# A change to a kernel

A Trainium2 kernel in raw Bass. Each change is traced through the code before it is run; then its result is given, and at the end why.

## The inputs

From the reference program:

~~~python
kernel_name = 'mk_adaln_attn_ffn_d1_seqx_r8_b8c92d'
~~~

The reference program's inputs, by name, type and shape:

~~~text
x: float32 [128, 32, 512]
cond_128: float32 [128, 128]
fside_S_0: float32 [32]
L0_cond_W0: float32 [128, 128]
L0_cond_b0: float32 [128]
L0_cond_W1: float32 [128, 128]
L0_cond_b1: float32 [128]
L0_cond_W2: float32 [128, 8]
L0_cond_b2: float32 [8]
L0_cond_weight: float32 [8, 32, 32, 1]
L0_cond_bias_k: float32 [8, 32]
L0_attn_in_proj_w: float32 [10304, 512]
L0_attn_conv_weight: float32 [6144, 4]
L0_attn_conv_bias: float32 [6144]
L0_attn_dt_bias: float32 [64]
L0_attn_A_log: float32 [64]
L0_attn_D: float32 [64]
L0_attn_norm_weight: float32 [4096]
L0_attn_out_proj_w: float32 [512, 4096]
L0_cond2_weight: float32 [32, 8, 9]
L0_cond2_c_weight: float32 [32, 128]
L0_ffn_qweight: int32 [8, 512, 16]
L0_ffn_lut4: float32 [512, 16]
L0_ffn_lut8: float32 [512, 256]
L0_ffn_bias: float32 [512]
~~~

## The kernel

This version passes the check below. Parts that the changes do not touch are left out, as marked.

~~~python
from contextlib import ExitStack
import concourse.bass as bass
from concourse import mybir
F32 = mybir.dt.float32
F32R = mybir.dt.float32r
I32 = mybir.dt.int32
U8 = mybir.dt.uint8
ALU = mybir.AluOpType
ACT = mybir.ActivationFunctionType
AX = mybir.AxisListType
ds = bass.ds
P = 128
NB, L, DM = 128, 32, 512
TOK = NB * L
BLK = 512
NBLK = TOK // BLK
TT = BLK // P
BT = P // L
KC = DM // P
H, HP, NS, G = 64, 64, 128, 8
INNER = H * HP
GN = G * NS
CONV = INNER + 2 * GN
HG = H // G
GI = INNER // G
CT = GI // P
TAPS = 4
EPS = 1e-5
NEXP = 8
NCODE = 256
OT = DM // P
NIT = G * NBLK
NW4, NW8 = 15, 17
NLOW = 16
# ... lines 35 to 43 left out
LOGA_CAP = 85.0
PASSES = ((0, 0), (0, 1), (1, 0))
NCV = 2 + CT
NPJ_ALL = NCV + CT
NWC = NCV + CT + KC
SEGB = TT * HG * L // 512
NSTAGE = 4
PREP = 8
NLD, NLD2 = 10, 4
TOP = 163808
LINE = 512
NEARLY = 9
RAW_AT = TOP - 4 * (TOK + 2 * TT * DM)
WT_BYTES = 4 * NPJ_ALL * 2 * DM
HT_BYTES = 4 * 2 * KC * BLK
# ... lines 59 to 63 left out
PROJ_BANK = (0, 1, 2, 0, 1, 2, 0, 1, 2, 0)
class Shared:
    pass
class Places:
    def __init__(self, nc, at, end):
        self.nc, self.at, self.end = nc, at, end
    def take(self, name, shape, dt=F32):
        self.at = (self.at + 31) // 32 * 32
        t = self.nc.alloc_sbuf_tensor_at(name, shape, dt, offset=self.at)
        size = {F32: 4, F32R: 4, I32: 4, U8: 1}[dt]
        for n in shape[1:]:
            size *= n
        self.at += size
        assert self.at <= self.end, name
        return t
    def skip_to_line_of(self, partner):
        self.at = (self.at + 31) // 32 * 32
        self.at += (partner - self.at) % LINE
        return self.at
# ... lines 83 to 88 left out
def weight_rows(a, n, g):
    if n >= NPJ_ALL:
        return a["L0_attn_out_proj_w"].rearrange("(m r) i -> r m i", r=R)[n - NPJ_ALL, :, ds(g * GI, GI)]
    first = ([2 * INNER + g * NS, 2 * INNER + GN + g * NS] + [INNER + g * GI + c * P for c in range(CT)]
             + [g * GI + c * P for c in range(CT)])
    return a["L0_attn_in_proj_w"][ds(first[n], P), :]
def mix_part(nc, a, sh, ctx):
    def sem(name):
        return ctx.enter_context(nc.semaphore(name))
    sb = Places(nc, sh.stage_at, sh.wot_at).take
    cond = sb("cond", [NB, 128])
    cond_t = sb("cond_t", [128, NB])
    cw = sb("cw", [L, 128])
    cw_t = sb("cw_t", [128, L])
    w0 = sb("w0", [128, 128])
    w1 = sb("w1", [128, 128])
    b0 = sb("b0", [128, 1])
    b1 = sb("b1", [128, 1])
    w2 = sb("w2", [128, NEXP])
    b2 = sb("b2", [NB, NEXP])
    bias_k = sb("bias_k", [NEXP, L])
    side = sb("side", [NB, L])
    h1 = sb("h1", [128, NB])
    h2 = sb("h2", [128, NB])
    logit = sb("logit", [NB, NEXP])
    nmax = sb("nmax", [NB, 1])
    esum = sb("esum", [NB, 1])
    erec = sb("erec", [NB, 1])
    att = sb("att", [NB, NEXP])
    att_t = sb("att_t", [NEXP, NB])
# ... lines 119 to 134 stand in the diff
    wdt_t = over_dtx.take("wdt_t", [P, 2, KC, H], F32R)
    ones_row = over_dtx.take("ones_row", [2, P], F32R)
    lut4 = over_dtx.take("lut4", [P, OT, NLOW])
    alog = over_dtx.take("alog", [P, H])
    dtb = over_dtx.take("dtb", [H, 1])
    byte_ones = over_dtx.take("byte_ones", [P, 4], U8)
    qw = Places(nc, sh.cbm_at, sh.cbm_at + 4 * TT * P).take("qw", [P, OT, 8, 16], I32)
    wdt = Places(nc, sh.segr_at + 12 * DM, sh.segr_at + 16 * DM).take("wdt", [H, DM])
    aggb_row = Places(nc, sh.acc_at, sh.acc_at + 16 * BLK).take("aggb_row", [2, 4 * BLK], F32R)
    p_mlp, p_wdt = sh.bank[4:6]
    p_h = sh.bank[2:4] + sh.bank[0:2]
# ... lines 146 to 155 stand in the diff
    s_act = sem("s1_act")
    s_dve = sem("s1_dve")
    s_rt = sem("s1_roundtrip")
    s_row = [sem(f"s1_bias_row{n}") for n in range(3)]
    s_rawin = [sem(f"s1_raw{n}") for n in range(NWC)]
# ... lines 161 to 166 stand in the diff
    s_lo = sem("s1_lo")
    s_hst = [sem(f"s1_hst{u}") for u in range(2)]
    s_dtp = sem("s1_dtp")
    s_dtabs = sem("s1_dtabs")
# ... lines 171 to 173 left out
    s_dt = sem("s1_dt")
    s_neg = sem("s1_neg")
    s_bits = sem("s1_bits")
    s_lutx = sem("s1_lutx")
    s_w4 = sem("s1_w4")
    s_plane = sem("s1_plane")
    sh.s_mixed = s_lo
    sh.s_turned = s_wps
# ... lines 182 to 190 stand in the diff
        k = n - NPJ_ALL
        return sh.wot[:, 0, :, k * P:(k + 1) * P], sh.bank[TURN[n]][:, :].rearrange("p (c d) -> p c d", c=CT)
    def low_of(n):
        if n < NPJ_ALL:
# ... lines 195 to 231 stand in the diff
                sp.wait_ge(s_hp, KC * (j + 1))
                load_x(block_at(j + 2), u)
            if j == 1:
                lo = block_at(4)
                sp.dma_start(aggb_row[:, 0:2 * BLK].bitcast(F32), rows[:, lo * BLK:(lo + 2) * BLK]).then_inc(s_row[1], 16)
            if j == 3:
                for place in (6, 7):
                    lo = block_at(place)
# ... lines 240 to 250 stand in the diff
            sp.wait_ge(s_hst[u], 16 * (NBLK // 2) + 16)
        sp.wait_ge(s_rt, 48)
    def gpsimd_part(pool):
        pool.memset(sh.ident[:, :], 0.0).then_inc(s_const, 1)
        pool.wait_ge(s_const, 1)
# ... lines 256 to 273 stand in the diff
            sel.append((0, [[L, BT], [1, L]], -1) if tri == "le" else (-1, [[-L, BT], [-1, L]], 1))
            for base, pat, cm in sel:
                pool.affine_select(out=v, in_=v, compare_op=ALU.is_ge, fill=0.0, base=base, pattern=pat,
                                   channel_multiplier=cm).then_inc(s_const, 1)
                n += 1
                pool.wait_ge(s_const, n)
        pool.memset(sh.neg_half[:, :], -0.5).then_inc(s_const, 1)
        pool.memset(sh.ones[:, :], 1.0).then_inc(s_const, 1)
        pool.memset(byte_ones[:, :], 1).then_inc(s_const, 1)
    def tensor_part(pe):
        def turn(n):
            pe.wait_ge(s_rawin[n], 16)
            if TURN_AFTER[n]:
                if TURN_AFTER[n] > NPJ_ALL:
                    pe.wait_ge(sh.s_wot, 16 * (TURN_AFTER[n] - NPJ_ALL))
                else:
                    pe.wait_ge(sh.s_wt[TURN_AFTER[n] - 1], 16)
# ... lines 291 to 338 stand in the diff
            if j > 1:
                pe.wait_ge(s_dtev, j - 1)
            for n, (l, r) in enumerate(PASSES):
                for k in range(KC):
                    ins = pe.matmul(p_dt[u][0:H, :], wdt_t[:, l, k, :], ht[u][:, r, k, :],
                                    start=(n == 0 and k == 0), stop=(n == 2 and k == KC - 1))
# ... lines 345 to 350 stand in the diff
                for t in range(TT):
# ... lines 352 to 371 stand in the diff
                    pe.wait_ge(s_row[2], 32)
                for k in (0, 1):
                    bias_row(j, k)
                for k in (0, 1):
# ... lines 376 to 379 left out
                for k in (2, 3):
                    mix_chunk(j, k)
                turn_dt(jj - 1)
            pe.wait_ge(s_x[1], 16 * jj + 16)
            for k in (0, 1):
# ... lines 385 to 442 stand in the diff
        def softplus_log(jj):
            act.wait_ge(s_dtT, jj + 1)
            if jj:
                act.wait_ge(s_dt, jj)
            act.activation(sp_e[:, :], p_dtT[jj % 2][:, :], ACT.Abs).then_inc(s_dtabs, 1)
            act.wait_ge(s_dtabs, jj + 1)
            act.activation(sp_e[:, :], sp_e[:, :], ACT.Exp, scale=-1.0).then_inc(s_dtexp, 1)
            act.wait_ge(s_dtexp, 2 * jj + 1)
            act.activation(sp_e[:, :], sp_e[:, :], ACT.Ln, bias=1.0).then_inc(s_dtexp, 1)
        def high(j, k):
            if k == 0:
# ... lines 454 to 459 stand in the diff
            high(j, 1)
            if jj:
                evict_dt(j - 1)
            high(j, 2)
            high(j, 3)
# ... lines 465 to 488 stand in the diff
        WORDS = OT * DM // 4
        def take_bits():
            v = bit_words.rearrange("p (n t w s) -> p n t w s", n=8, t=OT, s=8)
            for s in range(8):
                ins = dve.tensor_scalar(v[:, :, :, :, s], qw[:, :, :, :].rearrange("p t n w -> p n t w"), s,
                                        byte_ones[:, :].bitcast(I32), ALU.logical_shift_right, ALU.bitwise_and)
            ins.then_inc(s_bits, 1)
        dve.sem_inc(s_lo, KC)
        dve.wait_ge(s_pe, 1)
        dve.tensor_copy(cond_t[:, :], p_mlp[:, 0:NB]).then_inc(s_dve, 1)
        dve.tensor_copy(cw_t[:, :], p_mlp[:, NB:NB + L]).then_inc(s_dve, 1)
        dve.wait_ge(s_pe, 5)
        dve.tensor_tensor(logit[:, :], p_mlp[:, 192:192 + NEXP], b2[:, :], ALU.add).then_inc(s_dve, 1)
        dve.wait_ge(s_dve, 3)
        dve.tensor_reduce(nmax[:, :], logit[:, :], axis=AX.X, op=ALU.max, negate=True).then_inc(s_dve, 1)
        dve.wait_ge(s_act, 3)
        dve.reciprocal(erec[:, :], esum[:, :]).then_inc(s_dve, 1)
        dve.wait_ge(s_dve, 5)
        dve.tensor_scalar(att[:, :], att[:, :], erec[:, :], None, ALU.mult).then_inc(s_dve, 1)
# ... lines 508 to 519 stand in the diff
            dve.tensor_tensor(dst, src, hi.bitcast(F32), ALU.subtract).then_inc(ready, 16)
        for n in range(3):
            weight_low(n)
        dve.wait_ge(s_pe, 8)
        for u in range(2):
# ... lines 525 to 546 stand in the diff
        def join_high_bits():
            for b in (5, 6, 7):
                plane = bit_words[:, b * WORDS:(b + 1) * WORDS]
                ins = dve.tensor_scalar(plane, plane, b - 4, None, ALU.logical_shift_left)
            ins.then_inc(s_bits, 1)
            dve.wait_ge(s_bits, 4)
            for b in (4, 6):
                plane = bit_words[:, b * WORDS:(b + 1) * WORDS]
                ins = dve.tensor_tensor(plane, plane, bit_words[:, (b + 1) * WORDS:(b + 2) * WORDS], ALU.bitwise_or)
            ins.then_inc(s_bits, 1)
# ... lines 557 to 566 stand in the diff
            dve.wait_ge(s_dtexp, 2 * jj + 2)
            half = TT * H
            for u in range(2):
                slot = TT * block_at(2 * jj + u)
                ins = dve.scalar_tensor_tensor(sh.dt[:, slot:slot + TT, :].rearrange("p t h -> p (t h)"),
# ... lines 572 to 578 stand in the diff
                dve.tensor_scalar(dst.bitcast(I32), sh.mask0[:, jj, :], lut4[:, jj, 2 * n + 1:2 * n + 2].bitcast(I32),
                                  lut4[:, jj, 2 * n:2 * n + 1].bitcast(I32), ALU.bitwise_and, ALU.bitwise_xor).then_inc(s_w4, 1)
            def join(b, dst, src, done):
                if jj == 0:
# ... lines 583 to 628 stand in the diff
        dve.wait_ge(s_neg, 4)
        dve.wait_ge(s_dt, NBLK // 2)
    return sync_part, gpsimd_part, tensor_part, scalar_part, vector_part
def attend_part(nc, a, sh, ctx):
    def sem(name):
        return ctx.enter_context(nc.semaphore(name))
    place = Places(nc, next_place(nc), RAW_AT)
    sb = place.take
    sh.stage_at = place.at
    stage = [sb(f"stage{n}", [P, DM]) for n in range(NSTAGE)]
    wt, ht, acc = sh.wt, sh.ht, sh.acc
    sh.wot_at = place.at
    wot = sb("wot", [P, 2, CT, DM], F32R)
    sh.wnext_at = place.at
# ... lines 643 to 653 left out
    warm = sb("warm", [P, 1])
    gy_at = sh.gy_at = place.skip_to_line_of(sh.wot_at)
    gy = sb("gy", [P, CT, 2, BLK], F32R)
    sh.segr_at = place.skip_to_line_of(sh.mask_gtr_at)
    segr = sb("segr", [P, 2, TT * HG, L], F32R)
    decay = y[:, CT // 2:, :].rearrange("p c n -> p (c n)").rearrange("p (t h l) -> p t h l", t=TT, h=HG)
    sh.cbm_at = place.at
    cbm = sb("cbm", [P, TT, P])
    sh.cbm_flat = cbm[:, :, :].rearrange("p t n -> p (t n)")
    sh.dtx_at = place.at
# ... lines 664 to 666 left out
    sh.stage, sh.wot = stage, wot
    sh.acc_at = TOP + WT_BYTES + HT_BYTES
# ... lines 669 to 675 left out
    s_wt = [sem(f"s2_wt{n}") for n in range(NCV + CT)]
    s_wot = sem("s2_wot")
    sh.s_wt, sh.s_wot = s_wt, s_wot
# ... lines 679 to 694 left out
    s_exp = sem("s2_exp")
# ... lines 696 to 715 left out
    cw = a["L0_attn_conv_weight"]
# ... lines 717 to 719 left out
    def load_conv_params(g, queue):
        for lo, n, c0 in ((0, 1, INNER + g * NS), (1, 1, INNER + GN + g * NS), (2, CT, g * GI)):
            queue.dma_start(cvw[:, lo:lo + n, :], cw[ds(c0, n * P), :].rearrange("(c p) k -> p c k", p=P)).then_inc(s_cvp, 16)
            queue.dma_start(cvb[:, lo:lo + n], cb[ds(c0, n * P), :].rearrange("(c p) o -> p (c o)", p=P)).then_inc(s_cvp, 16)
    def first_params(sp):
        sp.sem_inc(s_accst, 16)
        sp.sem_inc(s_ht, 16)
        load_conv_params(0, sp)
        load_d_norm(0, sp)
    sh.first_params = first_params
# ... lines 730 to 733 left out
    def sync_part(sp):
# ... lines 735 to 743 left out
        def step(g, j, last, first=False):
# ... lines 745 to 747 left out
            turn = j == NBLK - 1 and not last
# ... lines 749 to 810 left out
    def gpsimd_part(pool):
# ... lines 812 to 821 left out
        for s in range(R):
            rows = slice(s * L, (s + 1) * L)
# ... lines 824 to 945 left out
    def scalar_part(act):
        def attend(g, j, prepare, first=False):
# ... lines 948 to 954 left out
            def high(c):
                act.wait_ge(s_u, CT * it + c + 1)
                act.activation(gy[:, c, 0, :], z[:, c, :], ACT.Copy).then_inc(s_uhi, 1)
                act.activation(y[:, c, :], y[:, c, :], ACT.Square).then_inc(s_sq, 1)
# ... lines 959 to 998 left out
    def vector_part(dve):
        lut8 = sh.lut8[:, :, :].rearrange("p t c -> p (t c)").bitcast(I32)
        la, lb, lc, ld = (x[:, :] for x in leaf)
        def attend(wt_tile, gl, j, prepare, first=False):
# ... lines 1003 to 1006 left out
            def pair(n, dst, done):
# ... lines 1008 to 1033 left out
            for n in range(NCV):
# ... lines 1035 to 1037 left out
                for k in range(1, TAPS):
                    src = bank[PROJ_BANK[n]][:, :].rearrange("p (b l) -> p b l", l=L)[:, :, 0:L - k]
                    dst = xc[:, n, :].rearrange("p (b l) -> p b l", l=L)[:, :, k:L]
# ... lines 1041 to 1148 left out
def mix_and_attend(nc, a, sh):
    with ExitStack() as ctx:
        sh.bank = sh.p_cv + [ctx.enter_context(nc.psum_tensor(f"bank{n}", [P, 512], F32)) for n in range(2, 8)]
# ... lines 1152 to 1155 left out
        with nc.Block() as block:
            @block.sync
            def _(sp):
# ... lines 1159 to 1161 left out
            def _(pool):
# ... lines 1163 to 1166 left out
            def _(pe):
# ... lines 1168 to 1171 left out
            def _(act):
# ... lines 1173 to 1176 left out
            def _(dve):
# ... lines 1178 to 1186 left out
def stage3(nc, a, sh, out):
    with ExitStack() as ctx:
        def sb(name, shape, dt=F32):
            return ctx.enter_context(nc.sbuf_tensor(name, shape, dt))
        def sem(name):
            return ctx.enter_context(nc.semaphore(name))
        w4, ctxb, bias, cbq = sh.w4_nat, sh.ctx_all, sh.bias, sh.cbq
# ... lines 1194 to 1197 left out
        xb = sb("x2b", [P, TT, DM])
# ... lines 1199 to 1235 left out
        with nc.Block() as block:
# ... lines 1237 to 1240 left out
            def _(sp):
# ... lines 1242 to 1273 left out
            def _(pool):
# ... lines 1275 to 1298 left out
            def _(pe):
# ... lines 1300 to 1342 left out
            def _(act):
# ... lines 1344 to 1347 left out
                def tile(j, t):
                    act.wait_ge(s_x3, TT * j + t + 3)
                    act.wait_ge(s_y, TT * j + t + 1)
                    act.activation(x3t[:, 0, t, :, :], x3[t % 2][:, :, :], ACT.Copy).then_inc(s_x3hi, 1)
# ... lines 1352 to 1363 left out
            def _(dve):
# ... lines 1365 to 1369 left out
                def weights_low(q):
                    for r in range(R):
                        dve.wait_ge(s_whi, R * q + r + 1)
                        dve.tensor_tensor(wq[:, q, 1, r, :], p_tr[R * q + r][:, :], wq[:, q, 0, r, :].bitcast(F32), ALU.subtract).then_inc(s_wlo, 1)
                dve.wait_ge(s_par, 32)
                def context(jj, u, t):
                    dve.wait_ge(s_cv, no(jj, u, t) + 1)
                    dve.wait_ge(s_x3lo, no(jj, u, t) + 1)
                    dve.tensor_tensor(x3[t % 2][:, :, :].rearrange("p r (b o) -> p r b o", o=L),
                                      p_cv[t % 2][:, :].rearrange("p (b r o) -> p r b o", r=R, o=L),
                                      ctxb[:, ds(no(jj, u, t) * P, P)].rearrange("p (b o) -> p b o", o=L).unsqueeze(1).to_broadcast([P, R, BT, L]),
                                      ALU.add).then_inc(s_x3, 1)
                def norm(jj, u, t):
                    dve.wait_ge(s_sq, no(jj, u, t) + 1)
                    dve.wait_ge(s_hot, 2 * no(jj, u, t) + 2)
                    dve.tensor_reduce(sqs[t % 2][:, :], sq[t % 2][:, :, :].rearrange("p r n -> p n r"), axis=AX.X, op=ALU.add).then_inc(s_sqs, 1)
# ... lines 1386 to 1390 left out
                def finish(jj, u, t):
# ... lines 1392 to 1396 left out
                    dve.scalar_tensor_tensor(res[u][:, t, :], p_y[t % 2][1][:, :], hot[:, t:t + 1], xb[:, t, :],
                                             ALU.mult, ALU.add).then_inc(s_half, 1)
                    dve.wait_ge(s_half, no(jj, u, t) + 1)
                    dve.scalar_tensor_tensor(res[u][:, t, :], p_y[t % 2][0][:, :], cold[:, t:t + 1], res[u][:, t, :],
                                             ALU.mult, ALU.add).then_inc(s_fin, 1)
# ... lines 1402 to 1419 left out
def build(nc, a, out):
    sh = Shared()
    with ExitStack() as ctx:
# ... lines 1423 to 1425 left out
        sh.ident = sb("ident", [P, P])
        sh.ones = sb("ones", [P, P])
        sh.w8 = sb("w8", [P, OT, DM])
        sh.cbn = sb("cbn", [P, CG, KW])
        sh.cbq = sb("cbq", [P, NQ, R, L])
        sh.gmask = sb("gmask", [P, P])
        def sem(name):
            return ctx.enter_context(nc.semaphore(name))
        sh.s_accst = sem("residual_stored")
        sh.s_cbn = sem("conv2_weights_loaded")
        sh.s_mask = sem("conv2_mask")
        sh.s_cbq = sem("conv2_weights_spread")
        sh.s_halo = sem("halo_zeroed")
        sh.s_w = sem("w4_loaded")
        sh.s_par = sem("ctx_bias_loaded")
        sh.s_x2 = [sem(f"rows_loaded{u}") for u in range(2)]
        sh.s_x2p = [[sem(f"phases_loaded{u}{h}") for h in range(2)] for u in range(2)]
        sh.s_cv = sem("conv2_done")
        sh.p_cv = [ctx.enter_context(nc.psum_tensor(f"p_cv{u}", [P, 512], F32)) for u in range(2)]
        def at_top(name, shape, offset, dt=F32):
            return nc.alloc_sbuf_tensor_at(name, shape, dt, offset=TOP + offset)
        sh.mix = nc.alloc_sbuf_tensor_at("mix", [P, NBLK * TT, P], F32, offset=RAW_AT)
        sh.xb = [nc.alloc_sbuf_tensor_at(f"xb{u}", [P, TT, DM], F32, offset=RAW_AT + 4 * TOK + 4 * TT * DM * u) for u in range(2)]
        sh.xc = nc.alloc_sbuf_tensor_at("xc", [P, NCV, BLK], F32, offset=RAW_AT)
# ... lines 1450 to 1456 stand in the diff
        sh.w4_nat = at_top("w4_nat", [P, OT, DM], W4_AT)
        sh.x2p0 = at_top("x2p0", [P, BLK // L, MW], X2P_AT)
        sh.x2_0 = at_top("x2_0", [P, TT, R, P], X2_AT)
        sh.ctx_all = at_top("ctx_all", [P, TOK], CTX_AT)
        sh.bias = at_top("bias", [P, DM], BIAS_AT)
# ... lines 1462 to 1464 left out
        sh.mask_cb = sb2("mask_cb", [P, P])
        sh.mask_gt = sb2("mask_gt", [P, P])
        sh.mask_gtr_at = next_place(nc)
        sh.mask_gtr = sb2("mask_gtr", [P, P], F32R)
        sh.mask_le = sb2("mask_le", [P, L])
        sh.neg_half = sb2("neg_half", [P, TT])
        sh.code_no = sb2("code_no", [P, NLOW])
        sh.dt = sb2("dt_all", [P, TOK // P, H])
        sh.neg_a = sb2("neg_a", [P, H])
        sh.mask0 = sb2("mask0", [P, OT, DM], I32)
        sh.low_bits = sb2("low_bits", [P, 4, OT, DM], U8)
        sh.hi = sb2("hi_code", [P, OT, DM], U8)
        sh.lut8 = sb2("lut8", [P, OT, NCODE])
        sh.h_d = nc.dram_tensor("h_d", (NBLK, P, 2 * KC * BLK), F32).ap()
        sh.acc_d = nc.dram_tensor("acc_d", (TOK, DM), F32).ap()
        sh.aggb_d = nc.dram_tensor("aggb_d", (2, NB, L), F32).ap()
        sh.ctxb_d = nc.dram_tensor("ctxb_d", (NB, L), F32).ap()
        sh.wt_d = nc.dram_tensor("wt_d", (G, NWC, P, 2 * KC * P), F32).ap()
        sh.w4_d = nc.dram_tensor("w4_d", (P, OT * DM), F32).ap()
# ... lines 1484 to 1504 left out
~~~

## The check

Each version is built for the chip and then run in the instruction-level simulator with its race detector on. The run must end, and the outputs must be finite and agree with the reference within bounds. A version can fail by a data race, a semaphore race, a deadlock, NaN or inf, wrong values, a read of memory that it has not written, or a refusal by the build. The simulator fills memory that was never written with NaN and refuses most reads of bytes that still belong to an earlier tile.

## Change 1, to the kernel above

~~~diff
--- before.py
+++ after.py
@@ -119,16 +119,15 @@
     att_p = sb("att_p", [NEXP, NB])
     aggb = sb("aggb", [NB, 2, L], F32R)
     ctxb = sb("ctxb", [NB, L])
-    mix, xb, bits = sh.mix, sh.xb, sh.bits
+    mix, xb = sh.mix, sh.xb
+    bits = Places(nc, sh.wot_at, sh.wnext_at).take("bits", [P, 8, OT, DM], U8)
     w4 = Places(nc, sh.wnext_at, sh.wnext_at + 4 * OT * DM).take("w4", [P, OT, DM])
     ht = [Places(nc, sh.gy_at, sh.gy_at + HT_BYTES).take("ht_out", [P, 2, KC, BLK], F32R), sh.ht]
-    raw = Places(nc, sh.gy_at, sh.gy_at + HT_BYTES).take("raw", [P, NEARLY - 1, DM])
-    raw_last = Places(nc, sh.wnext_at, sh.wnext_at + 4 * DM).take("raw_last", [P, DM])
     over_segr = Places(nc, sh.segr_at, sh.segr_at + 4 * 2 * TT * HG * L)
     leaf = [over_segr.take(f"leaf4_{n}", [P, DM]) for n in range(3)]
     sp_e = over_segr.take("sp_e", [P, 2 * TT * H])
-    over_segr = Places(nc, sh.segr_at, sh.segr_at + 4 * 2 * TT * HG * L)
-    turned = over_segr.take("turned", [P, 2, L // 2, L])
+    raw = [nc.alloc_sbuf_tensor_at(f"raw{n}", [P, DM], F32, offset=TOP + 4 * DM * (2 * n + 1)) for n in range(NPJ_ALL)]
+    turned = Places(nc, sh.wnext_at + 8 * DM, sh.wnext_at + 16 * DM).take("turned", [P, 2, L // 2, L])
     experts = Places(nc, sh.dtx_at, sh.dtx_at + 4 * L * L).take("experts", [NEXP, L * L])
     over_dtx = Places(nc, sh.dtx_at, sh.dtx_at + 4 * TT * GI)
     dt_v = over_dtx.take("dt_v", [H, 2, BLK])
@@ -146,10 +145,15 @@
     p_agg = sh.bank[0:2]
     p_dt = sh.bank[6:8]
     p_dtT = [p_mlp, p_wdt]
-    TURN = (3, 6, 7, 3, 6, 7, 6, 7, 6, 6, 3, 4, 5, 6)
-    TURN_AFTER = (0, 0, 0, 1, 2, 3, 5, 6, 7, 9, 0, 0, 0, 10)
-    s_ld = sem("s1_loaded")
-    s_ld2 = sem("s1_loaded_later")
+    TURN = (3, 6, 7, 4, 6, 7, 4, 5, 4, 5, 4, 6, 2, 3)
+    TURN_AFTER = (0, 0, 0, 0, 2, 3, 4, 0, 7, 8, 0, 0, 0, 0)
+    s_cond = sem("s1_cond_loaded")
+    s_net = [sem(f"s1_net{n}_loaded") for n in range(3)]
+    s_exp = sem("s1_experts_loaded")
+    s_side = sem("s1_side_loaded")
+    s_wdt = sem("s1_wdt_loaded")
+    s_dtp_in = sem("s1_dt_params_loaded")
+    s_zero = sem("s1_mix_zeroed")
     s_q = sem("s1_q_loaded")
     s_const = sem("s1_const")
     s_pe = sem("s1_pe")
@@ -161,6 +165,8 @@
     s_wps = sem("s1_weights_turned")
     s_whi = sem("s1_weights_high")
     s_mix = sem("s1_mix")
+    s_mix2 = sem("s1_mix_second_part")
+    s_mix3 = sem("s1_mix_third_part")
     s_x = [sem(f"s1_x{u}") for u in range(2)]
     s_hp = sem("s1_hp")
     s_hi = sem("s1_hi")
@@ -182,9 +188,9 @@
     def block_at(place):
         return (place + 1) % NBLK
     def raw_chunk(n):
-        if n < NEARLY - 1:
-            return raw[:, n, :]
-        return ([raw_last] + sh.stage + [sh.cbm_flat])[n - NEARLY + 1][:, :]
+        if n < NPJ_ALL:
+            return raw[n][:, :]
+        return sh.stage[n - NPJ_ALL][:, :]
     def high_of(n):
         if n < NPJ_ALL:
             return sh.wt[:, n, 0, :, :].rearrange("p k c -> p (k c)"), sh.bank[TURN[n]][:, :]
@@ -195,37 +201,46 @@
             return sh.wt[:, n, 1, :, :].rearrange("p k c -> p (k c)"), sh.s_wt[n]
         k = n - NPJ_ALL
         return sh.wot[:, 1, :, k * P:(k + 1) * P], sh.s_wot
-    def copy_block(copy, c):
+    def copy_block(copy, c, lo, hi):
         rows = slice(c * L, (c + 1) * L)
-        copy(mix[rows, :, c * L:(c + 1) * L], turned[rows, :, :, :].rearrange("p u o t -> p t (u o)")).then_inc(s_mix, 1)
+        return copy(mix[rows, lo:hi, c * L:(c + 1) * L], turned[rows, :, :, lo:hi].rearrange("p u o t -> p t (u o)"))
+    def act_copy(act):
+        return lambda dst, src: act.activation(dst, src, ACT.Copy)
     def by_position(plane):
         return plane.rearrange("p t (w s k) -> p t w k s", s=8, k=4)
     def sync_part(sp):
-        for dst, src in ((cond[:, :], a["cond_128"]), (w0[:, :], a["L0_cond_W0"]),
-                         (b0[:, :], a["L0_cond_b0"].rearrange("(p o) -> p o", o=1)),
-                         (w1[:, :], a["L0_cond_W1"]),
-                         (b1[:, :], a["L0_cond_b1"].rearrange("(p o) -> p o", o=1)),
-                         (w2[:, :], a["L0_cond_W2"])):
-            sp.dma_start(dst, src).then_inc(s_ld, 16)
+        sp.dma_start(cond[:, :], a["cond_128"]).then_inc(s_cond, 16)
+        sp.dma_start(w0[:, :], a["L0_cond_W0"]).then_inc(s_net[0], 16)
+        sp.dma_start(b0[:, :], a["L0_cond_b0"].rearrange("(p o) -> p o", o=1)).then_inc(s_net[0], 16)
+        sp.dma_start(w1[:, :], a["L0_cond_W1"]).then_inc(s_net[1], 16)
+        sp.dma_start(b1[:, :], a["L0_cond_b1"].rearrange("(p o) -> p o", o=1)).then_inc(s_net[1], 16)
+        sp.dma_start(w2[:, :], a["L0_cond_W2"]).then_inc(s_net[2], 16)
         x_blk = a["x"].rearrange("b i d -> (b i) d").rearrange("(j t p) d -> j p t d", t=TT, p=P)
         def load_x(j, u):
             sp.dma_start(xb[u][:, :, :], x_blk[ds(j, 1)].rearrange("o p t d -> p (o t) d")).then_inc(s_x[u], 16)
-        for n in range(NEARLY):
+        for n in range(5):
             sp.dma_start(raw_chunk(n), weight_rows(a, n, 0)).then_inc(s_rawin[n], 16)
         for u in range(2):
             sp.sem_inc(s_hst[u], 16)
-            load_x(block_at(u), u)
-        sp.wait_ge(s_dve, 10)
-        sp.dma_start(sh.aggb_d.rearrange("h b o -> b h o"), aggb[:, :, :].bitcast(F32)).then_inc(s_rt, 16)
-        sp.dma_start(sh.ctxb_d, ctxb[:, :]).then_inc(s_rt, 16)
-        sp.wait_ge(s_rt, 32)
+        load_x(block_at(0), 0)
+        for n in (5, 6):
+            sp.dma_start(raw_chunk(n), weight_rows(a, n, 0)).then_inc(s_rawin[n], 16)
+        load_x(block_at(1), 1)
+        for n in (7, 8, 9):
+            sp.dma_start(raw_chunk(n), weight_rows(a, n, 0)).then_inc(s_rawin[n], 16)
+        sh.first_params(sp)
         rows = sh.aggb_d.rearrange("h b o -> h (b o)")
-        sp.dma_start(aggb_row[:, :].bitcast(F32), rows[:, block_at(0) * BLK:(block_at(3) + 1) * BLK]).then_inc(s_row[0], 16)
         w_v = a["L0_cond2_weight"].rearrange("(q o) i k -> q i o k", o=CG)
         for s in range(R):
             for q in range(L // CG):
                 lo = s * L + q * CG
                 sp.dma_start(sh.cbn[lo:lo + CG, :, :], w_v[q]).then_inc(sh.s_cbn, 16)
+        sp.wait_ge(s_pe, 8)
+        sp.wait_ge(s_dve, 10)
+        sp.wait_ge(s_rt, 32)
+        sp.wait_ge(s_row[0], 32)
+        for n in range(NPJ_ALL, NWC):
+            sp.dma_start(raw_chunk(n), weight_rows(a, n, 0)).then_inc(s_rawin[n], 16)
         for j in range(NBLK):
             u = j % 2
             if j < NBLK - 2:
@@ -240,11 +255,6 @@
                     sp.dma_start(aggb_row[:, (place - 4) * BLK:(place - 3) * BLK].bitcast(F32), rows[:, lo * BLK:(lo + 1) * BLK]).then_inc(s_row[2], 16)
             sp.wait_ge(s_lo, KC * (j + 1) + KC)
             sp.dma_start(sh.h_d[block_at(j)], ht[u][:, :, :, :].rearrange("p a k n -> p (a k n)").bitcast(F32)).then_inc(s_hst[u], 16)
-            if j == 2:
-                sh.first_params(sp)
-            if j == 4:
-                for n in range(NEARLY, NWC):
-                    sp.dma_start(raw_chunk(n), weight_rows(a, n, 0)).then_inc(s_rawin[n], 16)
         sp.wait_ge(s_w4, NW4 * OT)
         sp.dma_start(sh.w4_d, w4[:, :, :].rearrange("p t i -> p (t i)")).then_inc(s_rt, 16)
         for u in range(2):
@@ -256,18 +266,20 @@
         pool.affine_select(out=sh.ident[:, :], in_=sh.ident[:, :], compare_op=ALU.not_equal, fill=1.0,
                            base=0, pattern=[[-1, P]], channel_multiplier=1).then_inc(s_const, 1)
         pool.memset(ones_row[:, :].bitcast(F32), 1.0).then_inc(s_const, 1)
-        pool.memset(mix[:, :, :], 0.0).then_inc(s_const, 1)
         q_v = a["L0_ffn_qweight"].rearrange("n (t p) w -> t p n w", p=P)
         for t in range(OT):
             pool.dma_start(qw[:, t, :, :], q_v[t]).then_inc(s_q, 16)
         pool.dma_start(lut4[:, :, :], a["L0_ffn_lut4"].rearrange("(t p) c -> p t c", p=P)).then_inc(s_q, 16)
         pool.dma_start(sh.lut8[:, :, :], a["L0_ffn_lut8"].rearrange("(t p) c -> p t c", p=P)).then_inc(s_q, 16)
+        pool.dma_start(dtb[:, :], a["L0_attn_dt_bias"].rearrange("(p o) -> p o", o=1)).then_inc(s_dtp_in, 16)
+        pool.dma_start(alog[:, :], a["L0_attn_A_log"].partition_broadcast(P)).then_inc(s_dtp_in, 16)
+        pool.memset(mix[:, :, :], 0.0).then_inc(s_zero, 1)
         pool.iota(sh.code_no[:, :], pattern=[[1, NLOW]], base=0, channel_multiplier=0,
                   allow_small_or_imprecise_dtypes=True).then_inc(s_const, 1)
         pool.memset(sh.mask_cb[:, :], 1.0).then_inc(s_const, 1)
         pool.memset(sh.mask_gt[:, :], 1.0).then_inc(s_const, 1)
-        pool.wait_ge(s_const, 7)
-        n = 7
+        pool.wait_ge(s_const, 6)
+        n = 6
         for m, tri in ((sh.mask_cb, "le"), (sh.mask_gt, "gt")):
             v = m[:, :].rearrange("p (c l) -> p c l", l=L)
             sel = [(0, [[-L, BT], [0, L]], 1), (L - 1, [[L, BT], [0, L]], -1)]
@@ -291,48 +303,57 @@
             for k in range(KC):
                 ins = pe.transpose(sh.bank[TURN[n]][:, k * P:(k + 1) * P], raw_chunk(n)[:, k * P:(k + 1) * P], sh.ident[:, :])
             ins.then_inc(s_wps, 1)
-        pe.wait_ge(s_ld, 16 * NLD)
+        def warm(times, where=p_wdt):
+            for _ in range(times):
+                pe.transpose(where[:, 0:P], sh.ident[:, :], sh.ident[:, :])
         pe.wait_ge(s_const, 2)
+        warm(6)
+        pe.wait_ge(s_cond, 32)
         pe.transpose(p_mlp[:, 0:NB], cond[:, :], sh.ident[:, :])
         pe.transpose(p_mlp[:, NB:NB + L], cw[:, :], sh.ident[0:L, 0:L]).then_inc(s_pe, 1)
+        warm(1)
         pe.wait_ge(s_dve, 2)
+        pe.wait_ge(s_net[0], 32)
         pe.matmul(p_mlp[:, 256:256 + NB], w0[:, :], cond_t[:, :], start=True, stop=True).then_inc(s_pe, 1)
         pe.matmul(p_h[0][:, 0:L], cond_t[:, :], cw_t[:, :], start=True, stop=True).then_inc(s_pe, 1)
+        warm(2)
+        pe.wait_ge(s_act, 1)
+        pe.wait_ge(s_net[1], 32)
+        pe.matmul(p_mlp[:, 384:384 + NB], w1[:, :], h1[:, :], start=True, stop=True).then_inc(s_pe, 1)
         turn(0)
-        pe.wait_ge(s_act, 1)
-        pe.matmul(p_mlp[:, 384:384 + NB], w1[:, :], h1[:, :], start=True, stop=True).then_inc(s_pe, 1)
+        pe.wait_ge(s_act, 2)
+        pe.wait_ge(s_net[2], 32)
+        pe.matmul(p_mlp[:, 192:192 + NEXP], h2[:, :], w2[:, :], start=True, stop=True).then_inc(s_pe, 1)
         turn(1)
-        pe.wait_ge(s_act, 2)
-        pe.matmul(p_mlp[:, 192:192 + NEXP], h2[:, :], w2[:, :], start=True, stop=True).then_inc(s_pe, 1)
-        turn(2)
+        warm(1)
         pe.wait_ge(s_dve, 6)
         pe.transpose(p_agg[0][0:NEXP, 0:NB], att[:, :], sh.ident[:, :]).then_inc(s_pe, 1)
+        turn(2)
         pe.wait_ge(s_dve, 7)
+        pe.wait_ge(s_exp, 32)
         pe.matmul(p_mlp[:, 208:208 + L], att_t[:, :], bias_k[:, :], start=True, stop=True).then_inc(s_pe, 1)
         for u in range(2):
             ins = pe.matmul(p_agg[u][:, :], att_p[:, :], experts[:, u * 512:(u + 1) * 512],
                             start=True, stop=True)
         ins.then_inc(s_pe, 1)
-        pe.wait_ge(s_ld2, 16 * NLD2)
+        pe.wait_ge(s_dve, 9)
+        turn(3)
+        pe.wait_ge(s_wdt, 16)
         for k in range(KC):
             ins = pe.transpose(p_wdt[:, k * H:(k + 1) * H], wdt[:, k * P:(k + 1) * P], sh.ident[0:H, 0:H])
         ins.then_inc(s_pe, 1)
-        for n in range(3, NEARLY):
-            turn(n)
-        pe.wait_ge(s_mix, BT)
-        def bias_row(j, k, last=False):
-            if not last:
-                pe.wait_ge(s_lo, KC * j + k + 1)
-            ins = pe.matmul(p_h[k][:, :], ones_row[:, :], aggb_row[:, j % 4 * BLK:(j % 4 + 1) * BLK],
-                            start=not last, stop=last, skip_group_check=True)
-            if last:
-                ins.then_inc(s_hp, 1)
-        def mix_chunk(j, k, alone=False):
+        turn(4)
+        pe.wait_ge(s_dve, 10)
+        warm(2, p_h[0])
+        def bias_row(j, k):
+            pe.wait_ge(s_lo, KC * j + k + 1)
+            pe.matmul(p_h[k][:, :], ones_row[:, :], aggb_row[:, j % 4 * BLK:(j % 4 + 1) * BLK],
+                      start=True, stop=False, skip_group_check=True)
+        def mix_chunk(j, k):
             for t in range(TT):
                 ins = pe.matmul(p_h[k][:, t * P:(t + 1) * P], xb[j % 2][:, t, k * P:(k + 1) * P], mix[:, TT * block_at(j) + t, :],
-                                start=(alone and t == 0), stop=(not alone and t == TT - 1), skip_group_check=True)
-            if not alone:
-                ins.then_inc(s_hp, 1)
+                                start=False, stop=(t == TT - 1), skip_group_check=True)
+            ins.then_inc(s_hp, 1)
         def dt_block(j):
             u = j % 2
             pe.wait_ge(s_lo, KC * (j + 1) + KC)
@@ -345,6 +366,8 @@
             ins.then_inc(s_dtp, 1)
         def turn_dt(jj):
             pe.wait_ge(s_dtev, 2 * jj + 2)
+            if jj < 2:
+                pe.wait_ge(sh.s_wt[8 + jj], 16)
             if jj > 1:
                 pe.wait_ge(s_dt, jj - 1)
             for u in range(2):
@@ -352,20 +375,26 @@
                     ins = pe.transpose(p_dtT[jj % 2][:, (TT * u + t) * H:(TT * u + t + 1) * H], dt_v[:, u, t * P:(t + 1) * P],
                                        sh.ident[0:H, 0:H])
             ins.then_inc(s_dtT, 1)
+        pe.wait_ge(s_const, 3)
+        pe.wait_ge(s_row[0], 32)
+        pe.wait_ge(sh.s_wt[0], 16)
+        pe.wait_ge(s_dve, 11)
+        for k in range(KC):
+            bias_row(0, k)
         pe.wait_ge(s_x[0], 16)
+        pe.wait_ge(s_mix, BT)
         for k in range(KC):
-            if k == 1:
-                pe.wait_ge(sh.s_wt[3], 16)
-            mix_chunk(0, k, alone=True)
-        pe.wait_ge(s_row[0], 16)
-        for k in range(KC):
-            bias_row(0, k, last=True)
-        pe.wait_ge(s_dve, 12)
-        pe.wait_ge(sh.s_wt[NEARLY - 1], 16)
+            mix_chunk(0, k)
+        turn(5)
+        turn(6)
         for jj in range(NBLK // 2):
             j = 2 * jj
             if jj:
                 pe.wait_ge(s_x[0], 16 * jj + 16)
+                if jj == 1:
+                    pe.wait_ge(s_mix2, BT)
+                elif jj == 2:
+                    pe.wait_ge(s_mix3, 2 * BT)
                 if jj == 2:
                     pe.wait_ge(s_row[1], 16)
                 elif jj == 3:
@@ -385,58 +414,68 @@
                 bias_row(j + 1, k)
             for k in (0, 1):
                 mix_chunk(j + 1, k)
+            if jj == 0:
+                pe.wait_ge(s_dve, 12)
+                pe.wait_ge(sh.s_wt[4], 16)
             dt_block(j)
+            if jj == 0:
+                turn(7)
+                turn(8)
             for k in (2, 3):
                 bias_row(j + 1, k)
             for k in (2, 3):
                 mix_chunk(j + 1, k)
+            if jj == 0:
+                turn(9)
+                pe.wait_ge(sh.s_wt[5], 16)
+        pe.wait_ge(s_dt, NBLK // 2 - 1)
+        turn(10)
         pe.wait_ge(s_dtev, NBLK - 1)
-        pe.wait_ge(s_dt, NBLK // 2 - 1)
-        for n in range(NEARLY, NEARLY + 4):
-            turn(n)
+        turn(11)
         dt_block(NBLK - 1)
-        for n in range(NEARLY + 4, NWC):
-            turn(n)
+        turn(12)
+        turn(13)
         pe.wait_ge(sh.s_wot, 48)
         turn_dt(NBLK // 2 - 1)
     def scalar_part(act):
-        for dst, src in ((cw[:, :], a["L0_cond2_c_weight"]), (b2[:, :], a["L0_cond_b2"].partition_broadcast(NB)),
-                         (experts[:, :], a["L0_cond_weight"].rearrange("k o i u -> k (o i u)")),
-                         (bias_k[:, :], a["L0_cond_bias_k"])):
-            act.dma_start(dst, src).then_inc(s_ld, 16)
-        for dst, src in ((side[:, :], a["fside_S_0"].partition_broadcast(NB)),
-                         (wdt[:, :], a["L0_attn_in_proj_w"][INNER + CONV:INNER + CONV + H, :]),
-                         (dtb[:, :], a["L0_attn_dt_bias"].rearrange("(p o) -> p o", o=1)),
-                         (alog[:, :], a["L0_attn_A_log"].partition_broadcast(P))):
-            act.dma_start(dst, src).then_inc(s_ld2, 16)
+        act.dma_start(cw[:, :], a["L0_cond2_c_weight"]).then_inc(s_cond, 16)
+        act.dma_start(b2[:, :], a["L0_cond_b2"].partition_broadcast(NB)).then_inc(s_net[2], 16)
+        act.dma_start(bias_k[:, :], a["L0_cond_bias_k"]).then_inc(s_exp, 16)
+        act.dma_start(experts[:, :], a["L0_cond_weight"].rearrange("k o i u -> k (o i u)")).then_inc(s_exp, 16)
+        act.dma_start(side[:, :], a["fside_S_0"].partition_broadcast(NB)).then_inc(s_side, 16)
         act.wait_ge(s_pe, 2)
         act.activation(h1[:, :], p_mlp[:, 256:256 + NB], ACT.Gelu, bias=b0[:, :]).then_inc(s_act, 1)
         def weight_high(n):
             act.wait_ge(s_wps, n + 1)
             dst, src = high_of(n)
             act.activation(dst, src, ACT.Copy).then_inc(s_whi, 1)
-        weight_high(0)
         act.wait_ge(s_pe, 4)
         act.activation(h2[:, :], p_mlp[:, 384:384 + NB], ACT.Gelu, bias=b1[:, :]).then_inc(s_act, 1)
+        weight_high(0)
         act.wait_ge(s_dve, 4)
         act.activation(att[:, :], logit[:, :], ACT.Exp, bias=nmax[:, :], accum_out=esum[:, :]).then_inc(s_act, 1)
         weight_high(1)
+        act.dma_start(wdt[:, :], a["L0_attn_in_proj_w"][INNER + CONV:INNER + CONV + H, :]).then_inc(s_wdt, 16)
+        act.wait_ge(s_dve, 9)
+        for h in range(2):
+            act.dma_start(aggb_row[h:h + 1, :].bitcast(F32), aggb[block_at(0) * (BLK // L):(block_at(3) + 1) * (BLK // L), h, :].bitcast(F32)).then_inc(s_row[0], 16)
+        act.dma_start(sh.aggb_d.rearrange("h b o -> b h o"), aggb[:, :, :].bitcast(F32)).then_inc(s_rt, 16)
+        act.wait_ge(s_dve, 10)
+        act.dma_start(sh.ctxb_d, ctxb[:, :]).then_inc(s_rt, 16)
         weight_high(2)
         act.wait_ge(s_dve, 11)
-        act.wait_ge(s_const, 4)
+        act.wait_ge(s_zero, 1)
         for c in (0, 1):
-            copy_block(lambda dst, src: act.activation(dst, src, ACT.Copy), c)
-        for n in range(3, NEARLY):
-            weight_high(n)
+            copy_block(act_copy(act), c, TT * block_at(0), TT * block_at(2)).then_inc(s_mix, 1)
+        weight_high(3)
         act.wait_ge(s_pe, 9)
         act.activation(wdt_t[:, 0, :, :].rearrange("p k h -> p (k h)"), p_wdt[:, 0:KC * H], ACT.Copy).then_inc(s_act, 1)
-        act.wait_ge(s_const, 15)
-        act.activation(sh.mask_gtr[:, :], sh.mask_gt[:, :], ACT.Copy).then_inc(s_neg, 1)
-        act.wait_ge(s_neg, 2)
-        act.activation(sh.neg_a[:, :], alog[:, :], ACT.Exp).then_inc(s_neg, 1)
+        weight_high(4)
         def evict_dt(j):
             u = j % 2
             act.wait_ge(s_dtp, j + 1)
+            if j == 0:
+                act.wait_ge(s_dtp_in, 32)
             if j > 1:
                 act.wait_ge(s_dtT, j // 2)
             act.activation(dt_v[:, u, :], p_dt[u][0:H, :], ACT.Identity, bias=dtb[:, :]).then_inc(s_dtev, 1)
@@ -454,6 +493,9 @@
                 act.wait_ge(s_hst[j % 2], 16 * (j // 2) + 16)
             act.wait_ge(s_hp, KC * j + k + 1)
             act.activation(ht[j % 2][:, 0, k, :], p_h[k][:, :], ACT.Copy).then_inc(s_hi, 1)
+        def low_plane(b):
+            act.activation(sh.low_bits[:, b, :, :].rearrange("p t (w k s) -> p t w k s", s=8, k=4), by_position(bits[:, b, :, :]),
+                           ACT.Copy).then_inc(s_plane, 1)
         for jj in range(NBLK // 2):
             j = 2 * jj
             high(j, 0)
@@ -465,24 +507,41 @@
             if jj:
                 softplus_log(jj - 1)
             else:
+                weight_high(5)
+                weight_high(6)
+                for c in range(BT):
+                    copy_block(act_copy(act), c, TT * block_at(2), TT * block_at(4)).then_inc(s_mix2, 1)
+            high(j + 1, 0)
+            high(j + 1, 1)
+            evict_dt(j)
+            if jj == 0:
+                weight_high(7)
+                weight_high(8)
+            high(j + 1, 2)
+            high(j + 1, 3)
+            if jj == 0:
+                weight_high(9)
                 act.wait_ge(s_bits, 1)
                 for b in (1, 2, 3):
-                    act.activation(sh.low_bits[:, b, :, :].rearrange("p t (w k s) -> p t w k s", s=8, k=4), by_position(bits[:, b, :, :]),
-                                   ACT.Copy).then_inc(s_plane, 1)
+                    low_plane(b)
+            elif jj == 1:
+                for c in range(BT):
+                    copy_block(act_copy(act), c, TT * block_at(4), NBLK * TT).then_inc(s_mix3, 1)
+                    copy_block(act_copy(act), c, 0, TT).then_inc(s_mix3, 1)
+                act.wait_ge(s_const, 14)
+                act.activation(sh.mask_gtr[:, :], sh.mask_gt[:, :], ACT.Copy).then_inc(s_neg, 1)
+                act.wait_ge(s_neg, 2)
+                act.activation(sh.neg_a[:, :], alog[:, :], ACT.Exp).then_inc(s_neg, 1)
+            elif jj == 2:
                 act.wait_ge(s_bits, 6)
                 act.activation(sh.hi[:, :, :].rearrange("p t (w k s) -> p t w k s", s=8, k=4), by_position(bits[:, 4, :, :]),
                                ACT.Copy).then_inc(s_plane, 1)
                 act.wait_ge(s_plane, 4)
-            high(j + 1, 0)
-            high(j + 1, 1)
-            evict_dt(j)
-            high(j + 1, 2)
-            high(j + 1, 3)
-        for n in range(NEARLY, NEARLY + 4):
-            weight_high(n)
+        weight_high(10)
+        weight_high(11)
         evict_dt(NBLK - 1)
-        for n in range(NEARLY + 4, NWC):
-            weight_high(n)
+        weight_high(12)
+        weight_high(13)
         softplus_log(NBLK // 2 - 1)
     def vector_part(dve):
         bit_words = bits[:, :, :, :].rearrange("p n t i -> p (n t i)").bitcast(I32)
@@ -508,12 +567,12 @@
         dve.wait_ge(s_pe, 6)
         dve.tensor_copy(att_t[:, :], p_agg[0][0:NEXP, 0:NB])
         dve.tensor_copy(att_p[:, :].rearrange("k (c t) -> k c t", c=BT), p_agg[0][0:NEXP, 0:NB].rearrange("k (t c) -> k c t", c=BT)).then_inc(s_dve, 1)
-        dve.wait_ge(s_ld2, 16 * NLD2)
         dve.wait_ge(s_pe, 7)
         dve.tensor_copy(aggb[:, 0, :], p_mlp[:, 208:208 + L]).then_inc(s_dve, 1)
-        dve.tensor_tensor(ctxb[:, :], p_h[0][:, 0:L], side[:, :], ALU.add).then_inc(s_dve, 1)
         dve.wait_ge(s_dve, 8)
         dve.tensor_tensor(aggb[:, 1, :], p_mlp[:, 208:208 + L], aggb[:, 0, :].bitcast(F32), ALU.subtract).then_inc(s_dve, 1)
+        dve.wait_ge(s_side, 16)
+        dve.tensor_tensor(ctxb[:, :], p_h[0][:, 0:L], side[:, :], ALU.add).then_inc(s_dve, 1)
         def weight_low(n):
             dve.wait_ge(s_whi, n + 1)
             (dst, ready), (hi, src) = low_of(n), high_of(n)
@@ -525,22 +584,24 @@
             ins = dve.transpose(turned[:, u, :, :].rearrange("p o t -> p (o t)"), p_agg[u][:, :])
         ins.then_inc(s_dve, 1)
         dve.wait_ge(s_dve, 11)
-        dve.wait_ge(s_const, 4)
+        dve.wait_ge(s_zero, 1)
         for c in (2, 3):
-            copy_block(dve.tensor_copy, c)
-        for n in range(3, NEARLY):
-            weight_low(n)
+            copy_block(dve.tensor_copy, c, TT * block_at(0), TT * block_at(2)).then_inc(s_mix, 1)
+        weight_low(3)
         dve.wait_ge(s_act, 4)
         dve.tensor_tensor(wdt_t[:, 1, :, :].rearrange("p k h -> p (k h)"), p_wdt[:, 0:KC * H],
                           wdt_t[:, 0, :, :].rearrange("p k h -> p (k h)").bitcast(F32), ALU.subtract).then_inc(s_dve, 1)
-        dve.wait_ge(s_neg, 1)
-        dve.tensor_scalar(alog[:, :], alog[:, :], LOGA_CAP, None, ALU.min).then_inc(s_neg, 1)
+        weight_low(4)
         dve.wait_ge(s_q, 16 * (OT + 2))
-        for lut in (lut4, sh.lut8):
-            pair = lut[:, :, :].rearrange("p t (c u) -> p t c u", u=2).bitcast(I32)
-            dve.tensor_tensor(pair[:, :, :, 1], pair[:, :, :, 1], pair[:, :, :, 0], ALU.bitwise_xor).then_inc(s_lutx, 1)
-        dve.wait_ge(s_const, 16)
+        dve.wait_ge(s_const, 15)
         take_bits()
+        def low_part(j, k):
+            dve.wait_ge(s_hi, KC * j + k + 1)
+            dve.tensor_tensor(ht[j % 2][:, 1, k, :], p_h[k][:, :], ht[j % 2][:, 0, k, :].bitcast(F32), ALU.subtract).then_inc(s_lo, 1)
+        for k in range(KC):
+            low_part(0, k)
+        weight_low(5)
+        weight_low(6)
         dve.wait_ge(s_bits, 1)
         dve.tensor_scalar(sh.mask0[:, :, :].rearrange("p t (w k s) -> p t w k s", s=8, k=4), by_position(bits[:, 0, :, :]), -1.0, None,
                           ALU.mult).then_inc(s_bits, 1)
@@ -557,10 +618,19 @@
             dve.wait_ge(s_bits, 5)
             plane = bit_words[:, 4 * WORDS:5 * WORDS]
             dve.tensor_tensor(plane, plane, bit_words[:, 6 * WORDS:7 * WORDS], ALU.bitwise_or).then_inc(s_bits, 1)
+        low_part(1, 0)
+        low_part(1, 1)
+        weight_low(7)
+        weight_low(8)
         dve.tensor_reduce(sh.mask_le[:, :], sh.mask_cb[:, :].rearrange("p (c l) -> p l c", l=L), axis=AX.X,
                           op=ALU.add).then_inc(s_bits, 1)
-        dve.wait_ge(s_neg, 3)
-        dve.tensor_scalar(sh.neg_a[:, :], sh.neg_a[:, :], -1.0, None, ALU.mult).then_inc(s_neg, 1)
+        join_high_bits()
+        for lut in (lut4, sh.lut8):
+            pair = lut[:, :, :].rearrange("p t (c u) -> p t c u", u=2).bitcast(I32)
+            dve.tensor_tensor(pair[:, :, :, 1], pair[:, :, :, 1], pair[:, :, :, 0], ALU.bitwise_xor).then_inc(s_lutx, 1)
+        low_part(1, 2)
+        low_part(1, 3)
+        weight_low(9)
         dve.wait_ge(s_bits, 3)
         dve.wait_ge(s_lutx, 2)
         def softplus(jj):
@@ -572,7 +642,7 @@
                                                p_dtT[jj % 2][:, u * half:(u + 1) * half], 0.0,
                                                sp_e[:, u * half:(u + 1) * half], ALU.max, ALU.add)
             ins.then_inc(s_dt, 1)
-        def low_pair(jj):
+        def decode(jj):
             def pair(n, dst, done=0):
                 if NW4 * jj + done:
                     dve.wait_ge(s_w4, NW4 * jj + done)
@@ -583,46 +653,43 @@
                     dve.wait_ge(s_plane, b)
                 dve.wait_ge(s_w4, NW4 * jj + done)
                 dve.copy_predicated(dst, sh.low_bits[:, b, jj, :], src).then_inc(s_w4, 1)
-            def low_part(u, k):
-                dve.wait_ge(s_hi, KC * (2 * jj + u) + k + 1)
-                dve.tensor_tensor(ht[u][:, 1, k, :], p_h[k][:, :], ht[u][:, 0, k, :].bitcast(F32), ALU.subtract).then_inc(s_lo, 1)
+            def next_low(n):
+                place = 2 * KC + 6 * jj + n
+                low_part(place // KC, place % KC)
+                if place in (3 * KC + 2, 5 * KC + 2, 7 * KC + 2):
+                    softplus(place // KC // 2 - 1)
             la, (lb, lc, ld) = w4[:, jj, :], [x[:, :] for x in leaf]
-            low_part(0, 0)
-            if jj == 0:
-                for k in range(1, KC):
-                    low_part(0, k)
-                join_high_bits()
-                dve.wait_ge(s_mix, BT)
             pair(0, la)
             pair(1, lb)
-            if jj:
-                low_part(0, 1)
             pair(2, lc)
+            next_low(0)
             join(1, la, lb, 2)
-            if jj:
-                low_part(0, 2)
             pair(3, ld)
+            next_low(1)
             pair(4, lb, 4)
-            if jj:
-                low_part(0, 3)
             join(1, lc, ld, 5)
             pair(5, ld, 7)
+            next_low(2)
             join(2, la, lc, 7)
-            low_part(1, 0)
             pair(6, lc, 9)
             join(1, lb, ld, 8)
-            low_part(1, 1)
+            next_low(3)
             pair(7, ld, 11)
-            low_part(1, 2)
+            next_low(4)
             join(1, lc, ld, 12)
-            if jj:
-                softplus(jj - 1)
-            low_part(1, 3)
+            if jj == 0:
+                dve.wait_ge(s_dtp_in, 32)
+                dve.wait_ge(s_neg, 1)
+                dve.tensor_scalar(alog[:, :], alog[:, :], LOGA_CAP, None, ALU.min).then_inc(s_neg, 1)
+            elif jj == 2:
+                dve.wait_ge(s_neg, 3)
+                dve.tensor_scalar(sh.neg_a[:, :], sh.neg_a[:, :], -1.0, None, ALU.mult).then_inc(s_neg, 1)
             join(2, lb, lc, 13)
+            next_low(5)
             join(3, la, lb, 14)
-        for jj in range(NBLK // 2):
-            low_pair(jj)
-        for n in range(NEARLY, NWC):
+        for jj in range(OT):
+            decode(jj)
+        for n in range(NPJ_ALL, NWC):
             weight_low(n)
         softplus(NBLK // 2 - 1)
         dve.wait_ge(s_hst[0], 16 * (NBLK // 2) + 16)
@@ -1450,7 +1517,6 @@
         sh.z = nc.alloc_sbuf_tensor_at("z", [P, CT, BLK], F32, offset=RAW_AT + 4 * NCV * BLK)
         sh.y = nc.alloc_sbuf_tensor_at("y", [P, CT, BLK], F32, offset=RAW_AT + 4 * (NCV + CT) * BLK)
         sh.leaf8 = [nc.alloc_sbuf_tensor_at(f"leaf8_{n}", [P, DM], F32, offset=RAW_AT + 4 * (NCV + 2 * CT) * BLK + 4 * DM * n) for n in range(2)]
-        sh.bits = at_top("bits", [P, 8, OT, DM], WT_BYTES, U8)
         sh.wt = at_top("wt", [P, NCV + CT, 2, KC, P], 0, F32R)
         sh.ht = at_top("ht", [P, 2, KC, BLK], WT_BYTES, F32R)
         sh.acc = at_top("acc", [P, TT, DM], WT_BYTES + HT_BYTES)
~~~

### Trace

1. The hunks, in order.
 - Placement: `bits` moves onto `wot`, `raw[n]` onto the region at `TOP`, `turned` onto the upper half of `w4`.
 - `TURN` and `TURN_AFTER` get new banks. `s_ld` and `s_ld2` are split into smaller load semaphores; `s_zero`, `s_mix2` and `s_mix3` are new.
 - `raw_chunk` is remapped, and `copy_block` takes a slot range.
 - `sync_part`: loads are reordered, `first_params` and the last four raw loads come earlier, and the `aggb_row` load goes to ACT.
 - `gpsimd_part`: the mix memset signals `s_zero`; `dtb` and `alog` load here.
 - `tensor_part`: warm transposes, turns spread out, bias row before mix.
 - `scalar_part` and `vector_part`: evictions and low parts interleaved, and `low_pair` becomes `decode`.
 - `build`: `sh.bits` goes.

2. Constants: NBLK=8, TT=4, BT=4, KC=4, CT=4, NCV=6, NPJ_ALL=10, NWC=14. `bits` is 8·4·512 = 16384 bytes and `wot` is 2·4·512·4 = 16384, so it fits. `raw[n]` at `TOP + 2048(2n+1)` is exactly `wt[:, n, 1]`. `turned` is 4096 bytes at wnext+4096 up to +8192, which is `w4[:, 2:4]`.

3. Does `raw[n]` get overwritten before it is read? Its overwriter is `weight_low(n)`, which waits `s_whi` n+1. That follows `weight_high(n)`, which waits `s_wps` n+1, set by the last transpose of `turn(n)`. All turns, highs and lows run in order 0 to 13. The chain closes.

4. `turned` under `w4`: `decode(2)` writes `w4[:, 2, :]` while ACT may still read `turned` for the third mix part. `decode(1)` ends with `next_low(5)`, place 8+6+5=19, which is `low_part(4, 3)` waiting `s_hi` 20. `high(4, 3)` needs `s_hp` 20, and PE issues block 4 only after `pe.wait_ge(s_mix3, 2 * BT)`. All eight reads are complete by then.

5. `bits` under `wot`: `weight_high(10)` writes `wot`. ACT reads plane 4 at jj=2 after `s_bits` 6 and waits `s_plane` 4, and planes 1 to 3 were read earlier on the same queue. DVE reads plane 0 into `mask0` (increment 2), before increment 6. Order of `s_bits`: take 1, mask0 2, mask_le 3, join 4, 5, 6, matching the waits in `join_high_bits`.

6. Stage buffers: `raw_chunk(10..13)` use stage 0 to 3, where cond, aggb, ctxb and the rest lie. SP waits `s_pe` 8, `s_dve` 10, `s_rt` 32 and `s_row[0]` 32. New DVE order: aggb high 8, low 9, ctxb 10, turned 11, wdt_t 12. The last PE use of att_p is `s_pe` 8, and the DMA reads of aggb and ctxb are covered by full counts. A stage refill in the attention part depends on `sh.s_turned`; those lines are left out.

7. Split loads. w0 and b0 give `s_net[0]` 32; w1 and b1 give 32; w2 (SP) and b2 (ACT) give 32; cond and cw give 32; bias_k and experts give 32. PE waits each full count, and ACT or DVE readers of b0, b1, b2 follow through `s_pe`. `side` has its own wait. `s_dtp_in` 32 is waited by ACT before `dtb` and by DVE before `alog`; ACT's later read of `alog` follows `s_neg` 2.

8. `s_const`: ident 1, 2, ones_row 3, iota 4, masks 5, 6; three selects for each mask reach 12; then 13, 14, byte_ones 15. The waits 3, 6, 14 and 15 fit. `mix` readiness is `s_zero`, waited by both copying engines.

9. PSUM banks. p_h = 2, 3, 0, 1; p_mlp = 4; p_wdt = 5; p_dt = 6, 7.
 - Early warms write bank 5 before anyone reads it; the last two write bank 2 after `s_dve` 10, when ctxb has read it.
 - `turn(3)` bank 4 follows `s_dve` 9, the last p_mlp read.
 - `turn(4)` bank 6 waits `s_wt[1]`, `turn(5)` bank 7 `s_wt[2]`, `turn(6)` bank 4 `s_wt[3]`.
 - `turn(7)` bank 5 follows `s_dve` 12, `turn(8)` bank 4 waits `s_wt[6]`, `turn(9)` bank 5 `s_wt[7]`.
 - `bias_row(0, k)`: bank 3 after `s_wt[0]`, banks 0 and 1 after `s_dve` 11.
 - `dt_block(0)` bank 6 after `s_wt[4]`; bank 7 after `s_wt[5]`.
 - `turn_dt(0)` and `(1)` wait `s_wt[8]` and `s_wt[9]`.
 - `turn(10)` bank 4 after `s_dt` 3, `turn(11)` bank 6 after `s_dtev` 7, `turn(12)` and `(13)` banks 2, 3 after the `s_lo` 36 in `dt_block(7)`.
 No two engines meet in a bank.

10. Accumulation: `bias_row` writes the whole bank with start=True, then four column slices add with start=False. The Trainium skill's PSUM page says a matmul without the first flag adds where the bit is set; the bias row sets all 512 columns over 128 partitions. The sum is the same.

11. Mix slots: part one covers 4..12 (blocks 1, 2), part two 12..20 (3, 4), part three 20..32 and 0..4. Block places 0, 1, then 2, 3, then 4..7 match, and PE waits 4, 4 and 8. Writers and the concurrent PE reads touch different slots.

12. Deadlock around jj=0. ACT: high(0), weight 5, 6, high(1,0..1), evict 0, weight 7, 8, high(1,2..3), weight 9, planes. PE: mix 0, turn 5, 6, mix 1 (k 0, 1), dt 0, turn 7, 8, mix (2, 3), turn 9. `turn(8)` needs low 6, which DVE does right after low(0); `turn(9)` needs low 7, after low(1,1). DVE's low(1,2) then needs only `high(1, 2)`. No cycle.

13. `s_neg`: DVE in `decode(0)` waits 1, between places 12 and 13. ACT gives it after `high(3, 3)`. Could that need place 13? `bias_row(3, 3)` waits `s_lo` 16 and `dt_block(2)` waits 16, that is `low_part(2, 3)`, place 11, already done. evict 2 needs `s_dtT` 1, which needs evict 1 and low 8. ACT then waits `s_neg` 2, which DVE gives. Closed.

14. Softplus: places 14, 22, 30 give indices 0, 1, 2. ACT's log 0, 1, 2 come before high(3), high(5), high(7), each ahead of its softplus; `softplus_log(2)` needs `s_dt` 2 from place 22. At the end, `turn(10)` waits `s_dt` 3 from place 30, after all mix chunks are issued. `s_wot` 48 needs low 12, ahead of `turn_dt(3)`. No cycle.

15. The new `aggb_row` load: `aggb_row[h:h+1, :]` is [1, 2048] and the source rows 16..80 are [64, 32], also 2048 elements in the order of the old DRAM row. Source partitions go through dim 0, which the skill's DMA page asks for. Shapes differ though counts agree; whether the builder accepts that is not printed. ACT waits `s_dve` 9, and PE waits 32. The later overwrite of slots 0 and 1 follows `s_hp` 8.

16. Weighing: no fault follows from printed lines. Remaining doubt is the unequal DMA shapes and the unseen refill of stage against the shifted turn numbers. The riskiest new access is `decode(2)` over `turned`, closed by `pe.wait_ge(s_mix3, 2 * BT)` through `s_hi` 20. The forecast is a pass.

Verdict before the run: it passes the check (chance of passing: 77 in 100).

### Result

The version passed the check.

## Why change 1 passed

A near version failed with a data race:

~~~text
RaceCondition: Single-core race (core 0)
READ(ones_row_130) without proper synchronization with prior op WRITE(ones_row_130) which is Pool instruction #8, but this READ is only synchronized with Pool instructions through #7.
Prior Instruction I-928 :  PL Memset out=[dt.float32@ones_row_130_set:[[128, 2], [1, 128]]] mode=Const constant=1065353216  update:S[s1_const]++1
Current Instruction I-1105 :  PE Matmult wait:S[s1_lo]>=1 out=[dt.float32@bank2_set:[[512, 128], [1, 512]]] in=[dt.float32r@aggb_row_137_set:[[2048, 2], [1, 512]], dt.float32r@ones_row_130_set:[[128, 2], [1, 128]]] start_tensor_calc=True stop_tensor_calc=False tile_size=(32, 128) tile_position=(0, 0) 
~~~

From that version to this one (the hunks that bear on the fault; 10 others are left out):

~~~diff
--- before.py
+++ after.py
@@ -374,4 +376,5 @@
                                        sh.ident[0:H, 0:H])
             ins.then_inc(s_dtT, 1)
+        pe.wait_ge(s_const, 3)
         pe.wait_ge(s_row[0], 32)
         pe.wait_ge(sh.s_wt[0], 16)
~~~

The change could most easily have broken at `ones_row`, a stationary operand that Pool writes and PE now reads earlier. In the kernel before, PE ran `pe.wait_ge(s_mix, BT)` ahead of every bias row. The copies behind `s_mix` waited for `s_const` 4, so the wait also covered the third increment, the memset of `ones_row`. Change 1 puts the block 0 bias rows ahead of the `s_mix` wait and lets the copies wait for `s_zero` instead.

The new line `pe.wait_ge(s_const, 3)` restores the order. Ident gives increments 1 and 2, and `ones_row` gives 3.

No other printed wait before the first bias row replaces it. `s_row[0]`, `s_wt[0]` and `s_dve` 11 trace back to PE, ACT, DVE and DMA work, with Pool only as far as `s_const` 2. The matmul's own `s_lo` wait is met at once by `dve.sem_inc(s_lo, KC)`.

The near version lacked that line. Its message names the pair: memset I-928, Pool instruction #8, and PE Matmult I-1105 into bank2, synchronized with Pool only through #7. The rule comes from the message and the code: a cross-engine read needs a wait that covers its producer. The skill's architecture page agrees that engines synchronize only through semaphores.

On a chip. No chip run of this version is shown, and a pass in the simulator leaves that open.

The trace in hindsight. The forecast was right. 

Step 8 decided the critical place: it counted "ones_row 3" and found that wait 3 fits. It did not say that the wait replaces the cover once given by `s_mix`, and step 16 ranked `decode(2)` over `turned` as riskiest instead. Step 10 examined the reordered bias rows only for accumulation, not for their operand.

The pass settles, for the simulator, step 15's doubt about unequal DMA shapes. It also settles the stage refill of steps 6 and 16, which rested on left-out lines.

To carry over. When a matmul is moved ahead of a wait, list every operand that wait covered indirectly, constants included, and find for each a remaining wait that covers its producer.
